# A change to a kernel

A Trainium2 kernel in raw Bass. Each change is traced through the code before it is run; then its result is given, and at the end why.

## The inputs

The reference program's inputs, by name, type and shape:

~~~text
x: float32 [8, 256, 128]
ctx_1024: float32 [8, 64, 128]
mask_SxS2_bk0: bool [256, 64]
L0_attn_Uq: float32 [8, 16, 32]
L0_attn_Vq: float32 [8, 32, 16]
L0_attn_bq: float32 [8, 16]
L0_attn_Uk: float32 [8, 16, 32]
L0_attn_Vk: float32 [8, 32, 16]
L0_attn_bk: float32 [8, 16]
L0_attn_Uv: float32 [8, 16, 32]
L0_attn_Vv: float32 [8, 32, 16]
L0_attn_bv: float32 [8, 16]
L0_xattn_Wq: float32 [128, 128]
L0_xattn_bq: float32 [128]
L0_xattn_Wk: float32 [128, 128]
L0_xattn_bk: float32 [128]
L0_xattn_Wv: float32 [128, 128]
L0_xattn_bv: float32 [128]
L0_xattn_Wo: float32 [128, 128]
L0_xattn_bo: float32 [128]
L0_ffn_router_w: float32 [8, 128]
L0_ffn_experts_bias: float32 [8]
L0_ffn_w1: float32 [8, 128, 256]
L0_ffn_w3: float32 [8, 128, 256]
L0_ffn_w2: float32 [8, 256, 128]
L0_ffn_sw1: float32 [1, 128, 256]
L0_ffn_sw3: float32 [1, 128, 256]
L0_ffn_sw2: float32 [1, 256, 128]
~~~

## The kernel

This version passes the check below. Parts that the changes do not touch are left out, as marked.

~~~python
from contextlib import ExitStack
import concourse.bass as bass
from concourse import mybir
from concourse.alu_op_type import AluOpType as ALU
F32 = mybir.dt.float32
BF16 = mybir.dt.bfloat16
U32 = mybir.dt.uint32
U8 = mybir.dt.uint8
ACT = mybir.ActivationFunctionType
AX_X = mybir.AxisListType.X
P = 128
B, S, D = 8, 256, 128
QT = S // P
NT = B * QT
H1, DH1, R1 = 8, 16, 32
H2, DH2, SK = 16, 8, 64
PAIRS = H2 // 2
E, HF = 8, 256
CH = HF // P
GT = 512
NG = B * S // GT
NE = E + 1
EPS = 1e-5
SCALE1 = 1.0 / DH1 ** 0.5
SCALE2 = 1.0 / DH2 ** 0.5
MASKED = -(2.0 ** 100)
TERMS = [3, 2, 1]
NTERM = sum(TERMS)
# ... lines 29 to 31 left out
C2 = SK
K2 = SK + NTERM * DH2
K2M = K2 + 2
SPLIT_STEPS = 3
LN_STEPS = 9
LN_STATS = 7
STAGES = 5
FIRST_FULL, LAST_FULL = STAGES, B - 1
N_STEPS = B + STAGES - 1
def pipeline(eng, step):
    def at(s):
        return [s - k if 0 <= s - k < B else None for k in range(STAGES)]
    for s in range(FIRST_FULL):
        step(at(s))
    with eng.Fori(FIRST_FULL, LAST_FULL + 1) as s:
        step([s - k for k in range(STAGES)])
    for s in range(LAST_FULL + 1, N_STEPS):
        step(at(s))
def on(b):
    return b is not None
def wait_alone(eng, sem, value, carrier):
    eng.wait_ge(sem, value)
    if not isinstance(value, int):
        eng.sem_inc(carrier, 1)
def decoder_kernel(nc, t):
    ctx = ExitStack()
    with ctx:
        def sb(name, shape, dt=F32):
            return ctx.enter_context(nc.sbuf_tensor(name, shape, dt))
        def pb(name, shape, dt=F32):
            return ctx.enter_context(nc.psum_tensor(name, shape, dt))
        def sem(name):
            return ctx.enter_context(nc.semaphore(name))
        ident = sb("ident", [P, P])
        identb = sb("identb", [P, P], BF16)
        headmask = sb("headmask", [P, 2, H1])
# ... lines 68 to 70 left out
        bqk = sb("bqk", [P, 2])
# ... lines 72 to 74 left out
        bx = sb("bx", [P, 3])
        ctxT = sb("ctxT", [P, B * SK])
        maskT = sb("maskT", [SK, S], U8)
# ... lines 78 to 80 left out
        xT = sb("xT", [P, S])
        xres = sb("xres", [P, NT, P])
        x1 = sb("x1", [P, QT, P])
        x2 = sb("x2", [P, QT, P])
        x2T = sb("x2T", [P, B * S])
        qk32 = sb("qk32", [P, 2 * S])
        qkparts = sb("qkparts", [P, 2, 3, S], BF16)
        qkrest = sb("qkrest", [P, 2 * S])
        q2_32 = sb("q2_32", [P, S])
# ... lines 90 to 98 left out
        v2cur = sb("v2cur", [P, PAIRS, 32])
        probs1 = sb("probs1", [P, H1, 2 * S])
        probs2 = sb("probs2", [P, 4, 2 * S])
        k2_32, k2rest = probs1[:, 0, :], probs1[:, 1, :]
        k2parts = probs1.bitcast(BF16)[:, 2:4, :].rearrange("p a q -> p (a q)")[:, 0:3 * B * SK]\
            .rearrange("p (a t) -> p a t", a=3)
        bdV, bdU = (probs2[:].rearrange("p a q -> p (a q)")[:, i * 6 * P:(i + 1) * 6 * P]
                    .rearrange("p (i c d) -> p i c d", i=3, c=2) for i in range(2))
        mx1 = sb("mx1", [P, QT, H1])
# ... lines 108 to 127 left out
        rs1 = sb("rs1", [P, QT])
        rs2 = sb("rs2", [P, QT])
        x1Ts = sb("x1Ts", [P, S])
        w1 = sb("w1", [P, NE, HF])
        w3 = sb("w3", [P, NE, HF])
        w2 = sb("w2", [P, NE, CH, P])
        rwT = sb("rwT", [P, E])
        ebB = sb("ebB", [P, E])
        iotaE = sb("iotaE", [P, E])
        logits = sb("logits", [P, NT, E])
        top = sb("top", [P, NT, 8])
        topi = sb("topi", [P, NT, 8], U32)
# ... lines 140 to 145 left out
        hid, silu = probs1[:, 0:2 * CH, :], probs1[:, 2 * CH:2 * CH + 2, :]
        acc = xres
        yout = probs2[:].rearrange("p a (m d) -> p (a m) d", d=P)
        st3 = sb("st3", [P, NT, 6])
        mv3 = sb("mv3", [P, NT, 2])
        ve3 = sb("ve3", [P, NT])
        rs3 = sb("rs3", [P, NT])
        nh3 = sb("nh3", [P, NT])
        ps_max = [pb(f"ps_max{i}", [P, 512]) for i in range(2)]
        ps_exp = [pb(f"ps_exp{i}", [P, 512]) for i in range(3)]
        ps_pv = pb("ps_pv", [P, 512])
        ps_in = pb("ps_in", [P, 512])
        ps_post = pb("ps_post", [P, 512])
        dram_qk = nc.dram_tensor("qk_parts", [B, 2, 3, P, S], BF16).ap()
        dram_q2 = nc.dram_tensor("q2_parts", [B, 3, P, S], BF16).ap()
        dram_k2 = nc.dram_tensor("k2_parts", [3, P, B * SK], BF16).ap()
        names = """loaded_low loaded_wx loaded_x loaded_xv loaded_res loaded_ffn
            consts_set ones_set bd_built w_ready w_kept k2_ready k2_kept k2_split k2_out k2_stacked v2_ready v2_kept
            mask_set rows_set rows_loaded res_set
            qk_ready qk_kept qk_split qk_out qk_stacked v_ready v_kept
# ... lines 166 to 175 left out
            def __init__(self, eng, name, base=0):
                self.eng, self.sem, self.base, self.k = eng, s[name], base, 0
            def inc(self, ins):
                ins.then_inc(self.sem, 1)
                self.k += 1
            def wait(self):
                wait_alone(self.eng, self.sem, self.base + self.k, s["carrier"])
            def then(self, ins):
                self.inc(ins)
                self.wait()
        def tiles_of(buf, b):
            return buf[:, bass.ds(b * QT, QT), :]
        def tokens_of(buf, b, n=S):
            return buf[:, bass.ds(b * n, n)]
        @block.sync
        def _(sp):
            def load(dst, src, name):
                sp.dma_start(dst, src).then_inc(s[name], 16)
            load(ident[:], t["ident"], "loaded_low")
            load(headmask[:], t["headmask"], "loaded_low")
            load(lowV[:], t["lowV"], "loaded_low")
            load(lowU[:], t["lowU"], "loaded_low")
            load(bqk[:], t["bqk"], "loaded_low")
            load(maskT[:], t["maskT"], "loaded_low")
            load(wx[:], t["wx"], "loaded_wx")
            load(bx[:], t["bx"], "loaded_wx")
            load(ctxT[:], t["ctxT"], "loaded_wx")
# ... lines 203 to 214 left out
            def stack_k(rows, parts, dh, name):
                at = 0
                for n in TERMS:
                    load(rows(at * dh, n * dh), parts[0:n].rearrange("a (d h) t -> (a d) (h t)", d=dh), name)
                    at += n
            def rows_of(buf, first=0):
                return lambda at, n: buf[first + at:first + at + n].rearrange("p h t -> p (h t)")
            load(xT[:], t["xT"][:, 0:S], "loaded_x")
            def step(b):
                b0, b1, b2, b3, b4 = b
                if on(b3):
                    wait_alone(sp, s["q2_out"], 16 * (b3 + 1), s["carrier"])
                    if on(b4):
                        wait_alone(sp, s["xsc_ready"], 4 * (b4 + 1), s["carrier"])
                    stack_q(rows_of(q2S, C2), dram_q2[b3], DH2, "q2_stacked")
                if on(b0):
                    wait_alone(sp, s["qk_ready"], b0 + 1, s["carrier"])
                    load(xT[:], t["xT"][:, bass.ds((b0 + 1) % B * S, S)], "loaded_x")
                if on(b0):
                    wait_alone(sp, s["qk_split"], SPLIT_STEPS * (b0 + 1), s["carrier"])
                    load(dram_qk[b0].rearrange("j a p t -> p (j a) t"),
                         qkparts[:].rearrange("p j a t -> p (j a) t"), "qk_out")
                if on(b1):
                    wait_alone(sp, s["mT_kept"], b1 + 1, s["carrier"])
                    load(qS[M1:M1 + 2, b1 % 2, :, :].rearrange("p h t -> p (h t)"), mrow1[:], "m_stacked")
                if on(b0):
                    wait_alone(sp, s["qk_out"], 16 * (b0 + 1), s["carrier"])
                    if not isinstance(b0, int) or b0 >= 2:
                        wait_alone(sp, s["sc_ready"], H1 * (b0 - 1), s["carrier"])
                    stack_q(rows_of(qS[:, b0 % 2]), dram_qk[b0, 0], DH1, "qk_stacked")
                    stack_k(rows_of(kS[:, b0 % 2]), dram_qk[b0, 1], DH1, "qk_stacked")
                if on(b0):
                    if on(b1):
                        wait_alone(sp, s["v_ready"], b1 + 1, s["carrier"])
                    load(xTv[:], t["xT"][:, bass.ds(b0 * S, S)], "loaded_xv")
                if on(b3):
                    wait_alone(sp, s["m2T_kept"], b3 + 1, s["carrier"])
                    load(q2S[K2:K2 + 2, :, :].rearrange("p h t -> p (h t)"), mrow2[:], "m2_stacked")
                if on(b2):
                    wait_alone(sp, s["q2_split"], SPLIT_STEPS * (b2 + 1), s["carrier"])
                    load(dram_q2[b2].rearrange("a p t -> p a t"), q2parts[:], "q2_out")
                if isinstance(b0, int) and b0 == 1:
                    sp.wait_ge(s["k2_split"], SPLIT_STEPS)
                    load(dram_k2.rearrange("a p t -> p a t"), k2parts, "k2_out")
                    sp.wait_ge(s["k2_out"], 16)
                    stack_k(rows_of(k2S, C2), dram_k2, DH2, "k2_stacked")
            pipeline(sp, step)
            outv = t["out"].rearrange("(n p) d -> p n d", p=P)
            for n in range(NT // 4):
                sp.wait_ge(s["ln3"], 4 + NT + 4 * (n + 1))
                load(outv[:, 4 * n:4 * n + 4, :], yout[:, 4 * n:4 * n + 4, :], "stored")
            sp.wait_ge(s["stored"], 16 * (NT // 4))
        @block.gpsimd
        def _(pool):
            g = nc.gpsimd
# ... lines 270 to 273 left out
            g.memset(neghalf[:], -0.5).then_inc(s["rows_set"], 1)
            g.memset(nh3[:], -0.5).then_inc(s["rows_set"], 1)
            g.memset(cw[:, :, E:NE], 1.0).then_inc(s["rows_set"], 1)
            def load_expert_weights(i):
                dst, routed, shared = ((w1, "w1", "sw1"), (w3, "w3", "sw3"), (w2, "w2", "sw2"))[i]
                pool.dma_start(dst[:, 0:E], t[routed]).then_inc(s["loaded_ffn"], 16)
                pool.dma_start(dst[:, E:NE], t[shared]).then_inc(s["loaded_ffn"], 16)
            def load_router():
                pool.dma_start(rwT[:], t["rwT"]).then_inc(s["loaded_ffn"], 16)
                pool.dma_start(ebB[:], t["ebias"].partition_broadcast(P)).then_inc(s["loaded_ffn"], 16)
                pool.dma_start(iotaE[:], t["iotaE"]).then_inc(s["loaded_ffn"], 16)
            def split(st, src, hi, mid, lo, rest):
                st.inc(g.tensor_tensor(mid, src, hi, ALU.subtract))
                st.then(g.tensor_tensor(rest, src, hi, ALU.subtract))
                st.then(g.tensor_tensor(lo, rest, mid, ALU.subtract))
            def split_k2():
                pool.wait_ge(s["k2_kept"], 2)
                split(Steps(pool, "k2_split"), k2_32, *(k2parts[:, a, :] for a in range(3)), k2rest)
            def add_value_bias():
                pool.wait_ge(s["loaded_res"], 48)
                g.tensor_tensor(xres[:], xres[:], bvB[:].unsqueeze(1).to_broadcast([P, NT, P]),
                                ALU.add).then_inc(s["res_set"], 1)
            def rstd(ln, name, b, mv, ve, rs):
                wait_alone(pool, s[ln], LN_STEPS * b + LN_STATS, s["carrier"])
                st = Steps(pool, name, 2 * b)
                st.then(g.tensor_scalar(ve[:], mv[:, :, 1], EPS, None, ALU.add))
                st.inc(g.tensor_tensor(rs[:], ve[:], neghalf[:], ALU.pow))
            def step(b):
                b0, b1, b2, b3, b4 = b
                if on(b0):
                    wait_alone(pool, s["qk_kept"], b0 + 1, s["carrier"])
                    wait_alone(pool, s["qk_out"], 16 * b0, s["carrier"])
                    split(Steps(pool, "qk_split", SPLIT_STEPS * b0), qk32[:].rearrange("p (j t) -> p j t", j=2),
                          *(qkparts[:, :, a, :] for a in range(3)), qkrest[:].rearrange("p (j t) -> p j t", j=2))
                    if isinstance(b0, int) and b0 == 0:
                        split_k2()
                        add_value_bias()
                    if isinstance(b0, int) and b0 in (1, 2, 3):
                        load_expert_weights(b0 - 1)
                        if b0 == 3:
                            load_router()
                if on(b2):
                    rstd("ln1", "rstd1", b2, mv1, ve1, rs1)
                if on(b4):
                    rstd("ln2", "rstd2", b4, mv2, ve2, rs2)
                if on(b2):
                    wait_alone(pool, s["ln1"], LN_STEPS * (b2 + 1), s["carrier"])
                    g.tensor_tensor(tiles_of(xres, b2), x1[:],
                                    boB[:].unsqueeze(1).to_broadcast([P, QT, P]), ALU.add).then_inc(s["res1"], 1)
                    wait_alone(pool, s["q2_kept"], 2 * (b2 + 1), s["carrier"])
                    wait_alone(pool, s["q2_out"], 16 * b2, s["carrier"])
                    split(Steps(pool, "q2_split", SPLIT_STEPS * b2), q2_32[:], *(q2parts[:, a, :] for a in range(3)),
                          q2rest[:])
                if on(b4):
                    wait_alone(pool, s["ln2"], LN_STEPS * (b4 + 1), s["carrier"])
                    g.tensor_copy(tiles_of(acc, b4), x2[:]).then_inc(s["acc_set"], 1)
            pipeline(pool, step)
            pool.wait_ge(s["ln3"], 4 + NT)
            st = Steps(pool, "rstd3")
            st.then(g.tensor_scalar(ve3[:], mv3[:, :, 1], EPS, None, ALU.add))
            st.inc(g.tensor_tensor(rs3[:], ve3[:], nh3[:], ALU.pow))
        @block.tensor
        def _(pe):
            mm = nc.tensor.matmul
# ... lines 338 to 353 left out
            def max_tile(b, i):
                if i >= 2:
                    pe.wait_ge(s["max_done"], H1 * b + i - 1)
                qt, hp = divmod(i, H1 // 2)
                for j in range(2):
                    h = 2 * hp + j
                    m = mm(ps_max[i % 2][:, j * S:(j + 1) * S], qS[0:K1, b % 2, h, qt * P:(qt + 1) * P],
                           kS[0:K1, b % 2, h, :], start=True, stop=True)
                m.then_inc(s["max_ready"], 1)
# ... lines 363 to 408 left out
            def transpose_heads(b, src, name):
                for qt in range(QT):
                    for g in range(2):
                        c = (qt * 2 + g) * P
                        m = tr(ps_post[:, c:c + P], src[:, g, qt * P:(qt + 1) * P], ident[:])
                m.then_inc(s[name], 1)
            def transpose_tiles(src, name):
                for qt in range(QT):
                    m = tr(ps_post[:, qt * P:(qt + 1) * P], src(qt), ident[:])
                m.then_inc(s[name], 1)
            def transpose_max(mneg, n, name):
                for qt in range(QT):
                    m = tr(ps_max[0].bitcast(BF16)[0:n, qt * P:(qt + 1) * P], mneg[:, qt, :], identb[:])
                m.then_inc(s[name], 1)
            def step(b):
# ... lines 424 to 450 left out
                if on(b2):
                    pe.wait_ge(s["o1_kept"], b2 + 1)
                    if not isinstance(b2, int) or b2 >= 1:
                        pe.wait_ge(s["q2_kept"], 2 * b2)
                    if on(b4):
                        pe.wait_ge(s["x2T_kept"], b4)
                    transpose_heads(b2, o1s, "o1T_ready")
                if on(b4):
                    xscore_tile(b4, 2)
# ... lines 460 to 468 left out
                    max_tile(b1, 6)
                if on(b4):
                    xpv_group(b4, 1)
                if on(b1):
                    max_tile(b1, 7)
                    if on(b0):
                        pe.wait_ge(s["qk_kept"], b0 + 1)
# ... lines 476 to 480 left out
                if on(b4):
                    pe.wait_ge(s["o2_kept"], b4 + 1)
                    if on(b2):
                        pe.wait_ge(s["ln1"], LN_STEPS * b2 + 2)
                    else:
                        pe.wait_ge(s["x2T_kept"], b4)
                    transpose_heads(b4, o2s, "o2T_ready")
                if on(b1):
                    pe.wait_ge(s["m_split"], 2 * (b1 + 1))
                    transpose_max(mneg1, 2 * H1, "mT_ready")
                if on(b3):
# ... lines 492 to 498 left out
                    pe.wait_ge(s["ln2"], LN_STEPS * b4 + 2)
                    transpose_tiles(lambda qt: att2[:, qt * H2:(qt + 1) * H2, :].rearrange("p h d -> p (h d)"),
                                    "att2T_ready")
                if on(b3):
                    if on(b1):
                        pe.wait_ge(s["mT_kept"], b1 + 1)
                    xmax_tile(b3, 1)
# ... lines 506 to 552 left out
                    pe.wait_ge(s["ln2"], LN_STEPS * (b4 + 1))
                    transpose_tiles(lambda qt: x2[:, qt, :], "x2T_ready")
            pipeline(pe, step)
            pe.wait_ge(s["x2T_kept"], B)
            pe.wait_ge(s["loaded_ffn"], 16 * 9)
            for n in range(NT):
                m = mm(ps_in[:, n * E:(n + 1) * E], x2T[:, n * P:(n + 1) * P], rwT[:], start=True, stop=True)
            m.then_inc(s["lg_ready"], 1)
            up = [(ps_exp[0], ps_exp[1]), (ps_exp[2], ps_pv)]
            down = [ps_max[0], ps_max[1]]
            def up_unit(g, u):
                gate, lin = up[u % 2]
                if not (isinstance(g, int) and u < 2):
                    pe.wait_ge(s["hid_done"], g * NE * CH + u - 1)
                e, c = divmod(u, CH)
                x = x2T[:, bass.ds(g * GT, GT)]
                mm(gate[:], w1[:, e, c * P:(c + 1) * P], x, start=True, stop=True)
                mm(lin[:], w3[:, e, c * P:(c + 1) * P], x, start=True, stop=True).then_inc(s["up_ready"], 1)
            def down_unit(g, e):
                n = g * NE + e
                pe.wait_ge(s["hid_done"], (n + 1) * CH)
                if not (isinstance(g, int) and e < 2):
                    pe.wait_ge(s["acc_done"], n - 1)
                for q in range(GT // P):
                    for c in range(CH):
                        m = mm(down[e % 2][:, q * P:(q + 1) * P], hid[:, (e % 2) * CH + c, q * P:(q + 1) * P],
                               w2[:, e, c, :], start=c == 0, stop=c == CH - 1)
                m.then_inc(s["down_ready"], 1)
            def group(g):
                for e in range(NE):
                    for c in range(CH):
                        up_unit(g, e * CH + c)
                    if e >= 1:
                        down_unit(g, e - 1)
                down_unit(g, NE - 1)
            group(0)
            with pe.Fori(1, NG) as g:
                group(g)
        @block.scalar
        def _(act):
            a = nc.scalar.activation
            def copy(out, in_, name, bias=None):
                if bias is None:
                    a(out, in_, ACT.Copy).then_inc(s[name], 1)
                else:
                    a(out, in_, ACT.Identity, bias=bias).then_inc(s[name], 1)
            act.wait_ge(s["w_ready"], 1)
            copy(wqkv[:].rearrange("p i d -> p (i d)"), ps_in[:, 0:3 * P], "w_kept")
            def exp1(b, h):
                act.wait_ge(s["sc_ready"], H1 * b + h + 1)
                a(probs1[:, h, :], ps_exp[(4 + h) % 3][:], ACT.Exp, scale=SCALE1).then_inc(s["exp_done"], 1)
            def step(b):
                b0, b1, b2, b3, b4 = b
                if on(b0):
                    act.wait_ge(s["qk_ready"], b0 + 1)
                    act.wait_ge(s["qk_split"], SPLIT_STEPS * b0)
                    act.wait_ge(s["qk_out"], 16 * b0)
                    for j in range(2):
                        a(qk32[:, j * S:(j + 1) * S], ps_in[:, j * S:(j + 1) * S], ACT.Identity, bias=bqk[:, j:j + 1])
                        m = a(qkparts[:, j, 0, :], ps_in[:, j * S:(j + 1) * S], ACT.Identity, bias=bqk[:, j:j + 1])
                    m.then_inc(s["qk_kept"], 1)
                    if isinstance(b0, int) and b0 == 0:
                        act.wait_ge(s["k2_ready"], 1)
                        copy(k2_32, ps_post[:], "k2_kept", bx[:, 1:2])
                        copy(k2parts[:, 0, :], ps_post[:], "k2_kept", bx[:, 1:2])
                if on(b2):
                    act.wait_ge(s["pv1_done"], 2 * (b2 + 1))
                    copy(o1s[:].rearrange("p g q -> p (g q)"), ps_pv[:], "o1_kept")
                if on(b4):
                    for i in range(4):
                        act.wait_ge(s["xsc_ready"], 4 * b4 + i + 1)
                        a(probs2[:, i, :], ps_exp[i % 3][:], ACT.Exp, scale=SCALE2).then_inc(s["xexp_done"], 1)
                if on(b4):
                    act.wait_ge(s["pv2_done"], 2 * (b4 + 1))
                    copy(o2s[:].rearrange("p g q -> p (g q)"), ps_pv[:], "o2_kept")
                if on(b1):
                    act.wait_ge(s["mT_ready"], b1 + 1)
                    act.wait_ge(s["m_stacked"], 16 * b1)
                    copy(mrow1[:], ps_max[0].bitcast(BF16)[0:2 * H1, 0:S], "mT_kept")
                if on(b4):
                    act.wait_ge(s["att2T_ready"], b4 + 1)
                    copy(att2T[:], ps_post[:, 0:S], "att2T_kept", bx[:, 2:3])
                if on(b1):
                    if isinstance(b1, int) and b1 == 0:
                        act.wait_ge(s["k2_out"], 16)
                    for h in range(4):
                        exp1(b1, h)
                if on(b2):
                    act.wait_ge(s["x1T_ready"], b2 + 1)
                    copy(x1Ts[:], ps_post[:, 0:S], "x1T_kept")
                if on(b1):
                    exp1(b1, 4)
                    exp1(b1, 5)
                if on(b2):
                    act.wait_ge(s["q2_ready"], b2 + 1)
                    act.wait_ge(s["q2_split"], SPLIT_STEPS * b2)
                    act.wait_ge(s["q2_out"], 16 * b2)
                    copy(q2_32[:], ps_post[:, S:2 * S], "q2_kept", bx[:, 0:1])
                    copy(q2parts[:, 0, :], ps_post[:, S:2 * S], "q2_kept", bx[:, 0:1])
                if on(b3):
                    act.wait_ge(s["m2T_ready"], b3 + 1)
                    act.wait_ge(s["m2_stacked"], 16 * b3)
                    copy(mrow2[:], ps_max[0].bitcast(BF16)[0:2 * H2, 0:S], "m2T_kept")
                if on(b1):
                    exp1(b1, 6)
                    exp1(b1, 7)
                if on(b4):
                    act.wait_ge(s["x2T_ready"], b4 + 1)
                    copy(tokens_of(x2T, b4), ps_post[:, 0:S], "x2T_kept")
            pipeline(act, step)
            act.wait_ge(s["route"], 2 * NT + 2)
            a(rw[:, :, 1], gap[:], ACT.Exp).then_inc(s["gap_exp"], 1)
            gates = [ps_exp[0], ps_exp[2]]
            def silus(g):
                for u in range(NE * CH):
                    act.wait_ge(s["up_ready"], g * NE * CH + u + 1)
                    if not (isinstance(g, int) and u < 2):
                        act.wait_ge(s["hid_done"], g * NE * CH + u - 1)
                    a(silu[:, u % 2, :], gates[u % 2][:], ACT.Silu).then_inc(s["silu_done"], 1)
# ... lines 672 to 674 left out
        @block.vector
        def _(dve):
            v = nc.vector
            dve.wait_ge(s["loaded_low"], 96)
            for i in range(3):
                for c in range(2):
                    mask = headmask[:, c, :].unsqueeze(2).to_broadcast([P, H1, DH1])
                    for dst, src in ((bdV, lowV), (bdU, lowU)):
                        order = "p (d h) -> p h d" if dst is bdU and i < 2 else "p (h d) -> p h d"
                        v.tensor_tensor(dst[:, i, c, :].rearrange(order, h=H1),
                                        src[:, i, c, :].unsqueeze(1).to_broadcast([P, H1, DH1]), mask,
                                        ALU.mult).then_inc(s["bd_built"], 1)
            v.tensor_copy(identb[:], ident[:]).then_inc(s["consts_set"], 1)
            v.tensor_scalar(maskneg[:], maskT[:], 0.0, MASKED, ALU.is_equal, ALU.mult).then_inc(s["consts_set"], 1)
            dve.wait_ge(s["consts_set"], 2)
            v.tensor_copy(q2S[0:SK, :, :], maskneg[:].unsqueeze(1).to_broadcast([SK, H2, S]))\
# ... lines 691 to 702 left out
            def max_tile(b, i):
                dve.wait_ge(s["max_ready"], H1 * b + i + 1)
                qt, hp = divmod(i, H1 // 2)
                v.tensor_reduce(mx1[:, qt, 2 * hp:2 * hp + 2], ps_max[i % 2][:].rearrange("p (h k) -> p h k", h=2),
                                AX_X, ALU.max).then_inc(s["max_done"], 1)
# ... lines 708 to 729 left out
            def apply_norm(st, x, b, y, mv, rs):
                for qt in range(QT):
                    st.inc(v.tensor_scalar(x[:, qt, :], y[:, qt, :], mv[:, qt, 0:1], rs[:, qt:qt + 1],
                                           ALU.subtract, ALU.mult))
            def step(b):
# ... lines 735 to 783 left out
                if on(b4):
                    dve.wait_ge(s["rstd2"], 2 * (b4 + 1))
                    apply_norm(ln2, x2, b4, y2, mv2, rs2)
                if on(b3):
                    if on(b4):
                        dve.wait_ge(s["pv2_done"], 2 * (b4 + 1))
                    else:
                        dve.wait_ge(s["v2_kept"], 4)
                        dve.wait_ge(s["ones_set"], 2)
                    v.tensor_copy(k2cur[:], k2S[:, :, bass.ds(b3 * SK, SK)]).then_inc(s["k2cur_set"], 1)
                    v.tensor_copy(v2cur[:], v2aug[:, b3, :, :]).then_inc(s["v2cur_set"], 1)
            pipeline(dve, step)
            dve.wait_ge(s["lg_ready"], 1)
            r = Steps(dve, "route")
            r.then(v.tensor_tensor(logits[:], ps_in[:, 0:NT * E].rearrange("p (n e) -> p n e", e=E),
                                   ebB[:].unsqueeze(1).to_broadcast([P, NT, E]), ALU.add))
            for n in range(NT):
                r.inc(v.max(top[:, n, :], logits[:, n, :]))
            r.wait()
            for n in range(NT):
                r.inc(v.max_index(topi[:, n, :], top[:, n, :], logits[:, n, :]))
            r.inc(v.tensor_tensor(gap[:], top[:, :, 1], top[:, :, 0], ALU.subtract))
            r.wait()
            r.inc(v.tensor_copy(topf[:], topi[:, :, 0:2]))
# ... lines 808 to 818 left out
            def accumulate(g, e):
                dve.wait_ge(s["down_ready"], g * NE + e + 1)
                if not (isinstance(g, int) and e == 0):
                    dve.wait_ge(s["acc_done"], g * NE + e)
                for q in range(GT // P):
                    n = g * (GT // P) + q
                    m = v.scalar_tensor_tensor(acc[:, n, :], down[e % 2][:, q * P:(q + 1) * P], cw[:, n, e:e + 1],
                                               acc[:, n, :], ALU.mult, ALU.add)
                m.then_inc(s["acc_done"], 1)
            def products(g):
                for e in range(NE):
                    if not (isinstance(g, int) and e < 2):
                        dve.wait_ge(s["down_ready"], g * NE + e - 1)
                    for c in range(CH):
                        dve.wait_ge(s["silu_done"], (g * NE + e) * CH + c + 1)
                        v.tensor_tensor(hid[:, (e % 2) * CH + c, :], silu[:, c, :], lins[c][:], ALU.mult)\
                            .then_inc(s["hid_done"], 1)
                    if e >= 1:
                        accumulate(g, e - 1)
                accumulate(g, NE - 1)
            dve.wait_ge(s["acc_set"], B)
            products(0)
            with dve.Fori(1, NG) as g:
                products(g)
            dve.wait_ge(s["acc_done"], NE * NG)
            ln3 = Steps(dve, "ln3")
            for n in range(NT):
                m = v.bn_stats(st3[:, n, :], acc[:, n, :])
                if n % 4 == 3:
                    ln3.inc(m)
            ln3.wait()
            for n in range(NT):
                ln3.inc(v.bn_aggr(mv3[:, n, :], st3[:, n, :]))
            dve.wait_ge(s["rstd3"], 2)
            for n in range(NT):
                ln3.inc(v.tensor_scalar(yout[:, n, :], acc[:, n, :], mv3[:, n, 0:1], rs3[:, n:n + 1],
                                        ALU.subtract, ALU.mult))
def kernel(**inputs):
    import numpy as np
    import concourse.bacc as bacc
# ... lines 859 to 862 left out
    def rows(w):
        return w.reshape(2, P, DH1).transpose(1, 0, 2)
# ... lines 865 to 877 left out
    a["maskT"] = c(i["mask_SxS2_bk0"].T)
    a["rwT"] = c(i["L0_ffn_router_w"].T)
    a["ebias"] = c(i["L0_ffn_experts_bias"])
    for n, src in (("w1", "w1"), ("w3", "w3"), ("sw1", "sw1"), ("sw3", "sw3")):
        a[n] = c(i["L0_ffn_" + src].transpose(1, 0, 2))
    for n in ("w2", "sw2"):
        w = i["L0_ffn_" + n]
        a[n] = c(w.reshape(w.shape[0], CH, P, D).transpose(2, 0, 1, 3))
# ... lines 886 to 892 left out
    a["iotaE"] = np.tile(np.arange(E, dtype=f), (P, 1))
    nc = bacc.Bacc("TRN2", target_bir_lowering=False, num_devices=1)
    t = {n: nc.dram_tensor("in_" + n, v.shape, mybir.dt.from_np(v.dtype), kind="ExternalInput").ap()
         for n, v in a.items()}
    t["out"] = nc.dram_tensor("out", [B * S, D], F32, kind="ExternalOutput").ap()
# ... lines 898 to 901 left out
~~~

## The check

Each version is built for the chip and then run in the instruction-level simulator with its race detector on. The run must end, and the outputs must be finite and agree with the reference within bounds. A version can fail by a data race, a semaphore race, a deadlock, NaN or inf, wrong values, a read of memory that it has not written, or a refusal by the build. The simulator fills memory that was never written with NaN and refuses most reads of bytes that still belong to an earlier tile.

## Change 1, to the kernel above

~~~diff
--- before.py
+++ after.py
@@ -3,6 +3,7 @@
 from concourse import mybir
 from concourse.alu_op_type import AluOpType as ALU
 F32 = mybir.dt.float32
+F32R = mybir.dt.float32r
 BF16 = mybir.dt.bfloat16
 U32 = mybir.dt.uint32
 U8 = mybir.dt.uint8
@@ -19,6 +20,7 @@
 CH = HF // P
 GT = 512
 NG = B * S // GT
+GQ = GT // P
 NE = E + 1
 EPS = 1e-5
 SCALE1 = 1.0 / DH1 ** 0.5
@@ -32,9 +34,11 @@
 C2 = SK
 K2 = SK + NTERM * DH2
 K2M = K2 + 2
+ROUTE_GAP = 2 * NT + 3
 SPLIT_STEPS = 3
 LN_STEPS = 9
 LN_STATS = 7
+LN3_STEPS = 3 * GQ
 STAGES = 5
 FIRST_FULL, LAST_FULL = STAGES, B - 1
 N_STEPS = B + STAGES - 1
@@ -49,6 +53,8 @@
         step(at(s))
 def on(b):
     return b is not None
+def last_step(b4):
+    return isinstance(b4, int) and b4 == B - 1
 def wait_alone(eng, sem, value, carrier):
     eng.wait_ge(sem, value)
     if not isinstance(value, int):
@@ -83,6 +89,8 @@
         x1 = sb("x1", [P, QT, P])
         x2 = sb("x2", [P, QT, P])
         x2T = sb("x2T", [P, B * S])
+        x2Th = sb("x2Th", [P, B * S], F32R)
+        x2Tl = sb("x2Tl", [P, B * S], F32R)
         qk32 = sb("qk32", [P, 2 * S])
         qkparts = sb("qkparts", [P, 2, 3, S], BF16)
         qkrest = sb("qkrest", [P, 2 * S])
@@ -99,9 +107,9 @@
         v2cur = sb("v2cur", [P, PAIRS, 32])
         probs1 = sb("probs1", [P, H1, 2 * S])
         probs2 = sb("probs2", [P, 4, 2 * S])
-        k2_32, k2rest = probs1[:, 0, :], probs1[:, 1, :]
-        k2parts = probs1.bitcast(BF16)[:, 2:4, :].rearrange("p a q -> p (a q)")[:, 0:3 * B * SK]\
-            .rearrange("p (a t) -> p a t", a=3)
+        k2_32 = sb("k2_32", [P, B * SK])
+        k2rest = sb("k2rest", [P, B * SK])
+        k2parts = sb("k2parts", [P, 3, B * SK], BF16)
         bdV, bdU = (probs2[:].rearrange("p a q -> p (a q)")[:, i * 6 * P:(i + 1) * 6 * P]
                     .rearrange("p (i c d) -> p i c d", i=3, c=2) for i in range(2))
         mx1 = sb("mx1", [P, QT, H1])
@@ -128,8 +136,9 @@
         rs1 = sb("rs1", [P, QT])
         rs2 = sb("rs2", [P, QT])
         x1Ts = sb("x1Ts", [P, S])
-        w1 = sb("w1", [P, NE, HF])
-        w3 = sb("w3", [P, NE, HF])
+        w13 = sb("w13", [P, 3, 2, HF])
+        w13h = sb("w13h", [P, NE, 2, HF], F32R)
+        w13l = sb("w13l", [P, NE, 2, HF], F32R)
         w2 = sb("w2", [P, NE, CH, P])
         rwT = sb("rwT", [P, E])
         ebB = sb("ebB", [P, E])
@@ -146,11 +155,11 @@
         hid, silu = probs1[:, 0:2 * CH, :], probs1[:, 2 * CH:2 * CH + 2, :]
         acc = xres
         yout = probs2[:].rearrange("p a (m d) -> p (a m) d", d=P)
-        st3 = sb("st3", [P, NT, 6])
-        mv3 = sb("mv3", [P, NT, 2])
-        ve3 = sb("ve3", [P, NT])
-        rs3 = sb("rs3", [P, NT])
-        nh3 = sb("nh3", [P, NT])
+        st3 = sb("st3", [P, GQ, 6])
+        mv3 = sb("mv3", [P, GQ, 2])
+        ve3 = sb("ve3", [P, GQ])
+        rs3 = sb("rs3", [P, GQ])
+        nh3 = sb("nh3", [P, GQ])
         ps_max = [pb(f"ps_max{i}", [P, 512]) for i in range(2)]
         ps_exp = [pb(f"ps_exp{i}", [P, 512]) for i in range(3)]
         ps_pv = pb("ps_pv", [P, 512])
@@ -159,7 +168,7 @@
         dram_qk = nc.dram_tensor("qk_parts", [B, 2, 3, P, S], BF16).ap()
         dram_q2 = nc.dram_tensor("q2_parts", [B, 3, P, S], BF16).ap()
         dram_k2 = nc.dram_tensor("k2_parts", [3, P, B * SK], BF16).ap()
-        names = """loaded_low loaded_wx loaded_x loaded_xv loaded_res loaded_ffn
+        names = """loaded_low loaded_bqk loaded_ident w_split x2T_split loaded_wx loaded_x loaded_xv loaded_res loaded_ffn loaded_shared loaded_router w_high
             consts_set ones_set bd_built w_ready w_kept k2_ready k2_kept k2_split k2_out k2_stacked v2_ready v2_kept
             mask_set rows_set rows_loaded res_set
             qk_ready qk_kept qk_split qk_out qk_stacked v_ready v_kept
@@ -191,12 +200,13 @@
         def _(sp):
             def load(dst, src, name):
                 sp.dma_start(dst, src).then_inc(s[name], 16)
-            load(ident[:], t["ident"], "loaded_low")
-            load(headmask[:], t["headmask"], "loaded_low")
             load(lowV[:], t["lowV"], "loaded_low")
             load(lowU[:], t["lowU"], "loaded_low")
-            load(bqk[:], t["bqk"], "loaded_low")
-            load(maskT[:], t["maskT"], "loaded_low")
+            load(headmask[:], t["headmask"], "loaded_low")
+            load(bqk[:], t["bqk"], "loaded_bqk")
+            load(xT[:], t["xT"][:, 0:S], "loaded_x")
+            load(ident[:], t["ident"], "loaded_ident")
+            load(maskT[:], t["maskT"], "loaded_ident")
             load(wx[:], t["wx"], "loaded_wx")
             load(bx[:], t["bx"], "loaded_wx")
             load(ctxT[:], t["ctxT"], "loaded_wx")
@@ -219,7 +229,6 @@
                     at += n
             def rows_of(buf, first=0):
                 return lambda at, n: buf[first + at:first + at + n].rearrange("p h t -> p (h t)")
-            load(xT[:], t["xT"][:, 0:S], "loaded_x")
             def step(b):
                 b0, b1, b2, b3, b4 = b
                 if on(b3):
@@ -255,15 +264,15 @@
                     load(dram_q2[b2].rearrange("a p t -> p a t"), q2parts[:], "q2_out")
                 if isinstance(b0, int) and b0 == 1:
                     sp.wait_ge(s["k2_split"], SPLIT_STEPS)
-                    load(dram_k2.rearrange("a p t -> p a t"), k2parts, "k2_out")
+                    load(dram_k2.rearrange("a p t -> p a t"), k2parts[:], "k2_out")
                     sp.wait_ge(s["k2_out"], 16)
                     stack_k(rows_of(k2S, C2), dram_k2, DH2, "k2_stacked")
             pipeline(sp, step)
             outv = t["out"].rearrange("(n p) d -> p n d", p=P)
-            for n in range(NT // 4):
-                sp.wait_ge(s["ln3"], 4 + NT + 4 * (n + 1))
-                load(outv[:, 4 * n:4 * n + 4, :], yout[:, 4 * n:4 * n + 4, :], "stored")
-            sp.wait_ge(s["stored"], 16 * (NT // 4))
+            with sp.Fori(0, NG) as g:
+                wait_alone(sp, s["ln3"], LN3_STEPS * (g + 1), s["carrier"])
+                load(outv[:, bass.ds(g * GQ, GQ), :], yout[:, bass.ds(g * GQ, GQ), :], "stored")
+            sp.wait_ge(s["stored"], 16 * NG)
         @block.gpsimd
         def _(pool):
             g = nc.gpsimd
@@ -274,21 +283,22 @@
             g.memset(neghalf[:], -0.5).then_inc(s["rows_set"], 1)
             g.memset(nh3[:], -0.5).then_inc(s["rows_set"], 1)
             g.memset(cw[:, :, E:NE], 1.0).then_inc(s["rows_set"], 1)
-            def load_expert_weights(i):
-                dst, routed, shared = ((w1, "w1", "sw1"), (w3, "w3", "sw3"), (w2, "w2", "sw2"))[i]
-                pool.dma_start(dst[:, 0:E], t[routed]).then_inc(s["loaded_ffn"], 16)
-                pool.dma_start(dst[:, E:NE], t[shared]).then_inc(s["loaded_ffn"], 16)
-            def load_router():
-                pool.dma_start(rwT[:], t["rwT"]).then_inc(s["loaded_ffn"], 16)
-                pool.dma_start(ebB[:], t["ebias"].partition_broadcast(P)).then_inc(s["loaded_ffn"], 16)
-                pool.dma_start(iotaE[:], t["iotaE"]).then_inc(s["loaded_ffn"], 16)
+            def load_expert(e, slot, w13_src, w2_src, name):
+                pool.dma_start(w13[:, slot], w13_src).then_inc(s[name], 16)
+                pool.dma_start(w2[:, e], w2_src).then_inc(s[name], 16)
+            def split_expert(e, slot, k):
+                wait_alone(pool, s["w_high"], k + 1, s["carrier"])
+                g.tensor_tensor(w13l[:, e], w13[:, slot], w13h[:, e], ALU.subtract).then_inc(s["w_split"], 1)
+            pool.dma_start(rwT[:], t["rwT"]).then_inc(s["loaded_router"], 16)
+            pool.dma_start(ebB[:], t["ebias"].partition_broadcast(P)).then_inc(s["loaded_router"], 16)
+            pool.dma_start(iotaE[:], t["iotaE"]).then_inc(s["loaded_router"], 16)
             def split(st, src, hi, mid, lo, rest):
                 st.inc(g.tensor_tensor(mid, src, hi, ALU.subtract))
                 st.then(g.tensor_tensor(rest, src, hi, ALU.subtract))
                 st.then(g.tensor_tensor(lo, rest, mid, ALU.subtract))
             def split_k2():
                 pool.wait_ge(s["k2_kept"], 2)
-                split(Steps(pool, "k2_split"), k2_32, *(k2parts[:, a, :] for a in range(3)), k2rest)
+                split(Steps(pool, "k2_split"), k2_32[:], *(k2parts[:, a, :] for a in range(3)), k2rest[:])
             def add_value_bias():
                 pool.wait_ge(s["loaded_res"], 48)
                 g.tensor_tensor(xres[:], xres[:], bvB[:].unsqueeze(1).to_broadcast([P, NT, P]),
@@ -307,11 +317,10 @@
                           *(qkparts[:, :, a, :] for a in range(3)), qkrest[:].rearrange("p (j t) -> p j t", j=2))
                     if isinstance(b0, int) and b0 == 0:
                         split_k2()
+                    if isinstance(b0, int) and b0 == 1:
                         add_value_bias()
-                    if isinstance(b0, int) and b0 in (1, 2, 3):
-                        load_expert_weights(b0 - 1)
-                        if b0 == 3:
-                            load_router()
+                        load_expert(E, 2, t["sw13"][:, 0], t["sw2"][:, 0], "loaded_shared")
+                    load_expert(b0, b0 % 2, t["w13"][:, b0], t["w2"][:, b0], "loaded_ffn")
                 if on(b2):
                     rstd("ln1", "rstd1", b2, mv1, ve1, rs1)
                 if on(b4):
@@ -327,11 +336,20 @@
                 if on(b4):
                     wait_alone(pool, s["ln2"], LN_STEPS * (b4 + 1), s["carrier"])
                     g.tensor_copy(tiles_of(acc, b4), x2[:]).then_inc(s["acc_set"], 1)
+                if on(b1):
+                    split_expert(b1, b1 % 2, b1)
+                elif isinstance(b2, int) and b2 == B - 1:
+                    split_expert(E, 2, E)
+                if on(b4):
+                    wait_alone(pool, s["x2T_kept"], 2 * (b4 + 1), s["carrier"])
+                    g.tensor_tensor(tokens_of(x2Tl, b4), tokens_of(x2T, b4), tokens_of(x2Th, b4),
+                                    ALU.subtract).then_inc(s["x2T_split"], 1)
             pipeline(pool, step)
-            pool.wait_ge(s["ln3"], 4 + NT)
-            st = Steps(pool, "rstd3")
-            st.then(g.tensor_scalar(ve3[:], mv3[:, :, 1], EPS, None, ALU.add))
-            st.inc(g.tensor_tensor(rs3[:], ve3[:], nh3[:], ALU.pow))
+            with pool.Fori(0, NG) as i:
+                wait_alone(pool, s["ln3"], LN3_STEPS * i + 2 * GQ, s["carrier"])
+                st = Steps(pool, "rstd3", 2 * i)
+                st.then(g.tensor_scalar(ve3[:], mv3[:, :, 1], EPS, None, ALU.add))
+                st.inc(g.tensor_tensor(rs3[:], ve3[:], nh3[:], ALU.pow))
         @block.tensor
         def _(pe):
             mm = nc.tensor.matmul
@@ -412,6 +430,10 @@
                         c = (qt * 2 + g) * P
                         m = tr(ps_post[:, c:c + P], src[:, g, qt * P:(qt + 1) * P], ident[:])
                 m.then_inc(s[name], 1)
+            def router(n0, n1):
+                for n in range(n0, n1):
+                    m = mm(ps_in[:, n * E:(n + 1) * E], x2T[:, n * P:(n + 1) * P], rwT[:], start=True, stop=True)
+                m.then_inc(s["lg_ready"], 1)
             def transpose_tiles(src, name):
                 for qt in range(QT):
                     m = tr(ps_post[:, qt * P:(qt + 1) * P], src(qt), ident[:])
@@ -453,7 +475,7 @@
                     if not isinstance(b2, int) or b2 >= 1:
                         pe.wait_ge(s["q2_kept"], 2 * b2)
                     if on(b4):
-                        pe.wait_ge(s["x2T_kept"], b4)
+                        pe.wait_ge(s["x2T_kept"], 2 * b4)
                     transpose_heads(b2, o1s, "o1T_ready")
                 if on(b4):
                     xscore_tile(b4, 2)
@@ -469,6 +491,9 @@
                     max_tile(b1, 6)
                 if on(b4):
                     xpv_group(b4, 1)
+                if last_step(b4):
+                    pe.wait_ge(s["loaded_router"], 48)
+                    router(0, 5)
                 if on(b1):
                     max_tile(b1, 7)
                     if on(b0):
@@ -483,8 +508,10 @@
                     if on(b2):
                         pe.wait_ge(s["ln1"], LN_STEPS * b2 + 2)
                     else:
-                        pe.wait_ge(s["x2T_kept"], b4)
+                        pe.wait_ge(s["x2T_kept"], 2 * b4)
                     transpose_heads(b4, o2s, "o2T_ready")
+                if last_step(b4):
+                    router(5, 10)
                 if on(b1):
                     pe.wait_ge(s["m_split"], 2 * (b1 + 1))
                     transpose_max(mneg1, 2 * H1, "mT_ready")
@@ -499,6 +526,8 @@
                     pe.wait_ge(s["ln2"], LN_STEPS * b4 + 2)
                     transpose_tiles(lambda qt: att2[:, qt * H2:(qt + 1) * H2, :].rearrange("p h d -> p (h d)"),
                                     "att2T_ready")
+                if last_step(b4):
+                    router(10, NT - QT)
                 if on(b3):
                     if on(b1):
                         pe.wait_ge(s["mT_kept"], b1 + 1)
@@ -553,11 +582,9 @@
                     pe.wait_ge(s["ln2"], LN_STEPS * (b4 + 1))
                     transpose_tiles(lambda qt: x2[:, qt, :], "x2T_ready")
             pipeline(pe, step)
-            pe.wait_ge(s["x2T_kept"], B)
-            pe.wait_ge(s["loaded_ffn"], 16 * 9)
-            for n in range(NT):
-                m = mm(ps_in[:, n * E:(n + 1) * E], x2T[:, n * P:(n + 1) * P], rwT[:], start=True, stop=True)
-            m.then_inc(s["lg_ready"], 1)
+            pe.wait_ge(s["x2T_kept"], 2 * B)
+            pe.wait_ge(s["route"], 1)
+            router(NT - QT, NT)
             up = [(ps_exp[0], ps_exp[1]), (ps_exp[2], ps_pv)]
             down = [ps_max[0], ps_max[1]]
             def up_unit(g, u):
@@ -565,9 +592,11 @@
                 if not (isinstance(g, int) and u < 2):
                     pe.wait_ge(s["hid_done"], g * NE * CH + u - 1)
                 e, c = divmod(u, CH)
-                x = x2T[:, bass.ds(g * GT, GT)]
-                mm(gate[:], w1[:, e, c * P:(c + 1) * P], x, start=True, stop=True)
-                mm(lin[:], w3[:, e, c * P:(c + 1) * P], x, start=True, stop=True).then_inc(s["up_ready"], 1)
+                xh, xl = x2Th[:, bass.ds(g * GT, GT)], x2Tl[:, bass.ds(g * GT, GT)]
+                for i, out in ((0, gate), (1, lin)):
+                    for j, (w, x) in enumerate(((w13l, xh), (w13h, xl), (w13h, xh))):
+                        m = mm(out[:], w[:, e, i, c * P:(c + 1) * P], x, start=j == 0, stop=j == 2)
+                m.then_inc(s["up_ready"], 1)
             def down_unit(g, e):
                 n = g * NE + e
                 pe.wait_ge(s["hid_done"], (n + 1) * CH)
@@ -585,6 +614,10 @@
                     if e >= 1:
                         down_unit(g, e - 1)
                 down_unit(g, NE - 1)
+            pe.wait_ge(s["loaded_ffn"], 32 * E)
+            pe.wait_ge(s["loaded_shared"], 32)
+            pe.wait_ge(s["w_split"], NE)
+            pe.wait_ge(s["x2T_split"], B)
             group(0)
             with pe.Fori(1, NG) as g:
                 group(g)
@@ -598,6 +631,12 @@
                     a(out, in_, ACT.Identity, bias=bias).then_inc(s[name], 1)
             act.wait_ge(s["w_ready"], 1)
             copy(wqkv[:].rearrange("p i d -> p (i d)"), ps_in[:, 0:3 * P], "w_kept")
+            def high_part(e, slot, k):
+                if isinstance(k, int) and k == E:
+                    act.wait_ge(s["loaded_shared"], 32)
+                else:
+                    act.wait_ge(s["loaded_ffn"], 32 * (k + 1))
+                copy(w13h[:, e], w13[:, slot], "w_high")
             def exp1(b, h):
                 act.wait_ge(s["sc_ready"], H1 * b + h + 1)
                 a(probs1[:, h, :], ps_exp[(4 + h) % 3][:], ACT.Exp, scale=SCALE1).then_inc(s["exp_done"], 1)
@@ -613,7 +652,7 @@
                     m.then_inc(s["qk_kept"], 1)
                     if isinstance(b0, int) and b0 == 0:
                         act.wait_ge(s["k2_ready"], 1)
-                        copy(k2_32, ps_post[:], "k2_kept", bx[:, 1:2])
+                        copy(k2_32[:], ps_post[:], "k2_kept", bx[:, 1:2])
                         copy(k2parts[:, 0, :], ps_post[:], "k2_kept", bx[:, 1:2])
                 if on(b2):
                     act.wait_ge(s["pv1_done"], 2 * (b2 + 1))
@@ -633,8 +672,6 @@
                     act.wait_ge(s["att2T_ready"], b4 + 1)
                     copy(att2T[:], ps_post[:, 0:S], "att2T_kept", bx[:, 2:3])
                 if on(b1):
-                    if isinstance(b1, int) and b1 == 0:
-                        act.wait_ge(s["k2_out"], 16)
                     for h in range(4):
                         exp1(b1, h)
                 if on(b2):
@@ -659,8 +696,13 @@
                 if on(b4):
                     act.wait_ge(s["x2T_ready"], b4 + 1)
                     copy(tokens_of(x2T, b4), ps_post[:, 0:S], "x2T_kept")
+                    copy(tokens_of(x2Th, b4), ps_post[:, 0:S], "x2T_kept")
+                if on(b1):
+                    high_part(b1, b1 % 2, b1)
+                elif isinstance(b2, int) and b2 == B - 1:
+                    high_part(E, 2, E)
             pipeline(act, step)
-            act.wait_ge(s["route"], 2 * NT + 2)
+            act.wait_ge(s["route"], ROUTE_GAP)
             a(rw[:, :, 1], gap[:], ACT.Exp).then_inc(s["gap_exp"], 1)
             gates = [ps_exp[0], ps_exp[2]]
             def silus(g):
@@ -675,7 +717,7 @@
         @block.vector
         def _(dve):
             v = nc.vector
-            dve.wait_ge(s["loaded_low"], 96)
+            dve.wait_ge(s["loaded_low"], 48)
             for i in range(3):
                 for c in range(2):
                     mask = headmask[:, c, :].unsqueeze(2).to_broadcast([P, H1, DH1])
@@ -684,6 +726,7 @@
                         v.tensor_tensor(dst[:, i, c, :].rearrange(order, h=H1),
                                         src[:, i, c, :].unsqueeze(1).to_broadcast([P, H1, DH1]), mask,
                                         ALU.mult).then_inc(s["bd_built"], 1)
+            dve.wait_ge(s["loaded_ident"], 32)
             v.tensor_copy(identb[:], ident[:]).then_inc(s["consts_set"], 1)
             v.tensor_scalar(maskneg[:], maskT[:], 0.0, MASKED, ALU.is_equal, ALU.mult).then_inc(s["consts_set"], 1)
             dve.wait_ge(s["consts_set"], 2)
@@ -784,6 +827,9 @@
                 if on(b4):
                     dve.wait_ge(s["rstd2"], 2 * (b4 + 1))
                     apply_norm(ln2, x2, b4, y2, mv2, rs2)
+                if last_step(b4):
+                    dve.wait_ge(s["loaded_router"], 48)
+                    rank_logits(r, 0, NT - QT)
                 if on(b3):
                     if on(b4):
                         dve.wait_ge(s["pv2_done"], 2 * (b4 + 1))
@@ -792,16 +838,18 @@
                         dve.wait_ge(s["ones_set"], 2)
                     v.tensor_copy(k2cur[:], k2S[:, :, bass.ds(b3 * SK, SK)]).then_inc(s["k2cur_set"], 1)
                     v.tensor_copy(v2cur[:], v2aug[:, b3, :, :]).then_inc(s["v2cur_set"], 1)
+            r = Steps(dve, "route")
+            def rank_logits(r, n0, n1):
+                dve.wait_ge(s["lg_ready"], 3 if n0 == 0 else 4)
+                r.then(v.tensor_tensor(logits[:, n0:n1, :], ps_in[:, n0 * E:n1 * E].rearrange("p (n e) -> p n e", e=E),
+                                       ebB[:].unsqueeze(1).to_broadcast([P, n1 - n0, E]), ALU.add))
+                for n in range(n0, n1):
+                    r.inc(v.max(top[:, n, :], logits[:, n, :]))
+                r.wait()
+                for n in range(n0, n1):
+                    r.inc(v.max_index(topi[:, n, :], top[:, n, :], logits[:, n, :]))
             pipeline(dve, step)
-            dve.wait_ge(s["lg_ready"], 1)
-            r = Steps(dve, "route")
-            r.then(v.tensor_tensor(logits[:], ps_in[:, 0:NT * E].rearrange("p (n e) -> p n e", e=E),
-                                   ebB[:].unsqueeze(1).to_broadcast([P, NT, E]), ALU.add))
-            for n in range(NT):
-                r.inc(v.max(top[:, n, :], logits[:, n, :]))
-            r.wait()
-            for n in range(NT):
-                r.inc(v.max_index(topi[:, n, :], top[:, n, :], logits[:, n, :]))
+            rank_logits(r, NT - QT, NT)
             r.inc(v.tensor_tensor(gap[:], top[:, :, 1], top[:, :, 0], ALU.subtract))
             r.wait()
             r.inc(v.tensor_copy(topf[:], topi[:, :, 0:2]))
@@ -825,6 +873,18 @@
                     m = v.scalar_tensor_tensor(acc[:, n, :], down[e % 2][:, q * P:(q + 1) * P], cw[:, n, e:e + 1],
                                                acc[:, n, :], ALU.mult, ALU.add)
                 m.then_inc(s["acc_done"], 1)
+            def last_norm(g):
+                ln3 = Steps(dve, "ln3", LN3_STEPS * g)
+                wait_alone(dve, s["acc_done"], NE * (g + 1), s["carrier"])
+                for q in range(GQ):
+                    ln3.inc(v.bn_stats(st3[:, q, :], acc[:, g * GQ + q, :]))
+                ln3.wait()
+                for q in range(GQ):
+                    ln3.inc(v.bn_aggr(mv3[:, q, :], st3[:, q, :]))
+                wait_alone(dve, s["rstd3"], 2 * (g + 1), s["carrier"])
+                for q in range(GQ):
+                    ln3.inc(v.tensor_scalar(yout[:, g * GQ + q, :], acc[:, g * GQ + q, :], mv3[:, q, 0:1],
+                                            rs3[:, q:q + 1], ALU.subtract, ALU.mult))
             def products(g):
                 for e in range(NE):
                     if not (isinstance(g, int) and e < 2):
@@ -835,24 +895,14 @@
                             .then_inc(s["hid_done"], 1)
                     if e >= 1:
                         accumulate(g, e - 1)
+                    if e == 2 and not isinstance(g, int):
+                        last_norm(g - 1)
                 accumulate(g, NE - 1)
             dve.wait_ge(s["acc_set"], B)
             products(0)
             with dve.Fori(1, NG) as g:
                 products(g)
-            dve.wait_ge(s["acc_done"], NE * NG)
-            ln3 = Steps(dve, "ln3")
-            for n in range(NT):
-                m = v.bn_stats(st3[:, n, :], acc[:, n, :])
-                if n % 4 == 3:
-                    ln3.inc(m)
-            ln3.wait()
-            for n in range(NT):
-                ln3.inc(v.bn_aggr(mv3[:, n, :], st3[:, n, :]))
-            dve.wait_ge(s["rstd3"], 2)
-            for n in range(NT):
-                ln3.inc(v.tensor_scalar(yout[:, n, :], acc[:, n, :], mv3[:, n, 0:1], rs3[:, n:n + 1],
-                                        ALU.subtract, ALU.mult))
+            last_norm(NG - 1)
 def kernel(**inputs):
     import numpy as np
     import concourse.bacc as bacc
@@ -878,8 +928,8 @@
     a["maskT"] = c(i["mask_SxS2_bk0"].T)
     a["rwT"] = c(i["L0_ffn_router_w"].T)
     a["ebias"] = c(i["L0_ffn_experts_bias"])
-    for n, src in (("w1", "w1"), ("w3", "w3"), ("sw1", "sw1"), ("sw3", "sw3")):
-        a[n] = c(i["L0_ffn_" + src].transpose(1, 0, 2))
+    for n in ("", "s"):
+        a[n + "w13"] = c(np.stack([i["L0_ffn_" + n + w].transpose(1, 0, 2) for w in ("w1", "w3")], axis=2))
     for n in ("w2", "sw2"):
         w = i["L0_ffn_" + n]
         a[n] = c(w.reshape(w.shape[0], CH, P, D).transpose(2, 0, 1, 3))
~~~

### Trace

1. Hunks, in order.
- Names: F32R; GQ = 512/128 = 4; ROUTE_GAP = 2*16+3 = 35; LN3_STEPS = 12; `last_step`.
- New buffers: x2Th, x2Tl; k2_32, k2rest and k2parts leave probs1; w13 (3 slots), w13h and w13l replace w1 and w3; st3, mv3, ve3, rs3, nh3 shrink to four tiles.
- Sync: loads reordered; `loaded_low` splits into `loaded_low`, `loaded_bqk`, `loaded_ident`; the first xT load moves up; output stores go into a Fori over ln3.
- Pool: one expert load per b0, router load at start, `split_expert`, x2Tl split, rstd3 loop, value bias moved to b0 == 1.
- PE: router in four pieces on ps_in, x2T_kept counts doubled, three float32r matmuls per up output.
- Act: `high_part`, second x2T copy, `k2_out` wait dropped, ROUTE_GAP.
- DVE: `loaded_low` 48, `loaded_ident` 32, `rank_logits`, `last_norm` per group.
- Host: w1 and w3 stacked into w13 and sw13.

2. Space. Additions per partition: x2Th and x2Tl 8 KiB each; k2 buffers 2+2+3 KiB; w13 6 KiB, w13h and w13l 18 KiB each; w1 and w3 give back 18 KiB. Net is about 47 KiB. Some allocations are left out, so no total is formed; the printed large ones plus this growth stay well under the roughly 208 KiB usable.

3. k2 leaving probs1. The removed `act.wait_ge(s["k2_out"], 16)` guarded exp1 writing probs1 over k2parts while the DMA read it. k2parts now has its own bytes, so the guard has no object. split_k2 still waits `k2_kept` 2, and the DMA still waits `k2_split` 3.

4. Load counts on Sync. `loaded_low` carries lowV, lowU and headmask: 48, matched by `dve.wait_ge(s["loaded_low"], 48)`, and the bd build reads exactly those three. `loaded_ident` carries ident and maskT: 32, awaited before `tensor_copy(identb[:], ident[:])` and the maskneg build. PE transposes by ident printed here consume DVE- and Act-made data much later; early PE lines are left out.

5. Who awaits bqk? `load(bqk[:], t["bqk"], "loaded_bqk")` is its only writer. The name `loaded_bqk` occurs in the names string and in this load, and in no added line as a wait. The name is new, so an untouched left-out line cannot hold a wait on it. Before the change, bqk counted in the 96 that DVE awaited ahead of bd_built, which led through w_ready to Act.

6. Who reads bqk? Act, at b0 = 0: `a(qk32[:, j * S:(j + 1) * S], ps_in[...], ACT.Identity, bias=bqk[:, j:j + 1])`. The printed Act waits before it are w_ready 1, qk_ready 1, qk_split 0 and qk_out 0. w_ready stems from bd_built, now only 48 of lowV, lowU, headmask. qk_ready needs the projected xT, hence at most loaded_x, and w_kept. None of these counts the bqk DMA.

7. Could xT's completion imply bqk's? bqk is issued just before xT on the same Sync queue. The Trainium skill's DMA page states that completion is not FIFO per issuing engine, and that a DMA's own full semaphore count is what shows its data has landed. xT reaching 16 therefore does not order bqk's write before Act's read. The suspicion holds: DMA write and Act read of bqk are unordered at the first step. If a checker credited queue order between the two loads, this would not show; that is the main doubt.

8. Expert slots. At step s Pool loads expert s into slot s%2, last held by s-2. `split_expert(s-2)` ran at the end of step s-1 after w_high s-1, so Act's read is finished. Pool's own read is followed by the qk_split of step s, whose `then` waits complete before `load_expert`; the GpSimd queue is strict FIFO per core and an instruction completes only on all eight cores, so the read is over.

9. `loaded_ffn` counts. Each expert adds 32. At step 1, Pool issues load 1 after qk_kept 2; Act reaches `act.wait_ge(s["loaded_ffn"], 32 * (k + 1))` with k = 0 only at the end of step 1, after giving that qk_kept. So loads 0 and 1 may both be in flight on one semaphore, and 32 can be made from parts of both. The same at a middle step s: high_part(s-1) waits 32*s while load s is issued. The DMA page warns of precisely this sharing (two DMAs in flight on one semaphore). A second fault, in the class of a semaphore race, met a step after bqk. The shared expert has its own 32 and is clean.

10. Router and ranking. At s = 11, b4 = 7. router(0,5) reads batches 0 to 2; at s = 10 the else branch waited x2T_kept 12, covering batches 0 to 5. router(5,10) and router(10,14) follow the wait for 14, covering batches 0 to 6. DVE waits lg_ready 3, adds, and `pe.wait_ge(s["route"], 1)` keeps the last router off ps_in until that read ends. route: 1+14+14 = 29, then 1+2+2 = 34, gap 35 = ROUTE_GAP. Agreed. Other PE lines in those steps are partly left out.

11. x2T and up matmuls. Act gives two x2T_kept per batch; Pool waits 2*(b4+1) before x2Tl; PE waits x2T_split 8, w_split 9, loaded_ffn 256 and loaded_shared 32 before group 0. w_high reaches 8 at s = 8, then E follows at s = 9 by `elif b2 == B - 1`. The up accumulation is one bank, 512 fp32 columns, start on j = 0 only: legal.

12. Final norm. For group g, ln3 runs 12g to 12g+12. DVE waits 12g+4 after stats; Pool waits 12g+8; DVE waits rstd3 2(g+1); Sync waits 12(g+1). Pool rewriting rs3 for g+1 needs 12g+20, past the reads of rs3 at 12g+12. mv3 is rewritten after rstd3 for the previous group. `last_norm(g-1)` waits acc_done 9g, which is group g-1 complete; groups touch disjoint acc tiles. NG = 4 and last_norm(3) runs after the loop. No cycle appears.

13. Weighing. Routing, final norm and slot reuse close. Two faults remain: bqk read by Act with no semaphore linking it to its load, met in the first step, and loaded_ffn shared by overlapping loads, from step 1. The first comes earlier and lies in the code on every schedule. The forecast is a data race on bqk, with queue order credited by the checker as the way it could still pass.

Verdict before the run: it fails with a data race (chance of passing: 22 in 100).

### Result

The version failed with a semaphore race.

~~~text
SemaphoreRace: Activation (I-2722) waits for semaphore $109 loaded_ffn >= 32, which can be met by Pool (I-386) (incremented it to 16), Pool (I-387) (incremented it to 32) and also by Pool (I-399) (incremented it to 48), Pool (I-400) (incremented it to 64): on hardware the wait may pass after either.
~~~

## Trying a fix

Step 9 found this: Activation's `loaded_ffn >= 32` is for expert 0 (I-386, I-387), while Pool already has expert 1 (I-399, I-400) in flight. Pool must await `32 * b0` before issuing load `b0`. Step 5's unawaited `loaded_bqk` is mended in Act too.

~~~diff
--- before.py
+++ after.py
@@ -321,4 +321,5 @@
                         add_value_bias()
                         load_expert(E, 2, t["sw13"][:, 0], t["sw2"][:, 0], "loaded_shared")
+                    wait_alone(pool, s["loaded_ffn"], 32 * b0, s["carrier"])
                     load_expert(b0, b0 % 2, t["w13"][:, b0], t["w2"][:, b0], "loaded_ffn")
                 if on(b2):
@@ -631,4 +632,5 @@
                     a(out, in_, ACT.Identity, bias=bias).then_inc(s[name], 1)
             act.wait_ge(s["w_ready"], 1)
+            act.wait_ge(s["loaded_bqk"], 16)
             copy(wqkv[:].rearrange("p i d -> p (i d)"), ps_in[:, 0:3 * P], "w_kept")
             def high_part(e, slot, k):
~~~

Each load's two increments now follow the increments that Act's `32 * (k + 1)` counts, in unrolled steps and in the Fori alike. The loads depend on no later Pool work, so the new wait closes no cycle. The bqk wait orders its DMA before both bias reads. What remains is a hidden fault: reuse of a `w13` slot, where Pool's own read is covered only by a later Pool instruction's awaited completion, or a left-out line. Chance of passing: 77 in 100.

The patched version passed the check.

The run confirms that `32 * b0` before each load removes the reported race; the patched version was not run on a chip. The patch cures that fault and keeps the staged expert loads. It gives up the overlap of successive experts' loads, and Pool's later work in a step now queues behind the previous pair. The `loaded_bqk` wait was not tested alone, so the pass does not show that it was needed.

## Why change 1 failed

The deciding rule is the one on the Trainium skill's DMA page: completions of two in-flight DMAs on one semaphore can fill each other's count, and the page records stale reads from this on trn2.

On a chip, Act could copy `w13` before all of it had landed (not run).

An increment that a wait did not count is safe when it is ordered after the wait, or after the increments that the wait counted. The patch supplies the second order. Before the change the only printed wait on this semaphore was for the total, `16 * 9`, to which all nine DMAs had to contribute, so no later load could stand in for an earlier one.

The trace in hindsight. Step 9 reached the reported fault, with the right wait and the right counts. Step 13 went wrong in putting `bqk` first, as lying "in the code on every schedule". Step 7 had left open whether the checker credits queue order. Step 13 repeated that doubt, yet let it stand as the way to a pass, although step 9's fault would have remained. Step 9's fault rests on counts and on a printed order of issue alone, and should have ranked first.

Step 7 also went too far. No printed line waits on `loaded_bqk`, and the DMA page denies FIFO completion per issuing engine, but its reason is that two DMAs may use different numbers of SDMA engines. The same page says that a semaphore increment lands only after every earlier write from its SDMA engine. `bqk` and the first `xT` tile both span 128 partitions, so both likely use all 16 engines. The full count of `xT`, which a left-out PE line likely awaits ahead of `qk_ready`, then covers `bqk`. The message names only `loaded_ffn`, and the patched version mended both places at once.

To carry over. When a single wait for a total becomes staged waits on one DMA semaphore, check that each later load's increments are ordered after the earlier wait or after the increments that it counts, or give the loads that may be in flight together semaphores of their own. Rank a fault that rests on counts alone above one that depends on whether the checker credits queue order.
